# A change to a kernel

A Trainium2 kernel in raw Bass. Each change is traced through the code before it is run; then its result is given, and at the end why.

## The inputs

From the reference program:

~~~python
kernel_name = 'mk_gps_d1_gnn_r16_032e58'
~~~

The reference program's inputs, by name, type and shape:

~~~text
x: float32 [3125, 256]
src: int32 [103125]
dst: int32 [103125]
edge_type_8: int32 [103125]
L0_gnn_weights: float32 [3, 8, 256, 256]
L0_gnn_roots: float32 [3, 256, 256]
L0_gnn_biases: float32 [3, 256]
L0_mix_W_qkv: float32 [256, 384]
L0_mix_W_out: float32 [128, 256]
L0_mix_b_out: float32 [256]
L0_ffn_Wr: float32 [256, 8]
L0_ffn_br: float32 [8]
L0_ffn_ln_g: float32 [8, 256]
L0_ffn_ln_b: float32 [8, 256]
L0_ffn_W1: float32 [8, 256, 1024]
L0_ffn_b1: float32 [8, 1024]
L0_ffn_W2: float32 [8, 1024, 256]
L0_ffn_b2: float32 [8, 256]
~~~

## The kernel

This version passes the check below. Parts that the changes do not touch are left out, as marked.

~~~python
import concourse.bass as bass
from concourse import mybir
from contextlib import ExitStack
F32 = mybir.dt.float32
I32 = mybir.dt.int32
U32 = mybir.dt.uint32
ALU = mybir.AluOpType
ACT = mybir.ActivationFunctionType
AXX = mybir.AxisListType.X
P = 128
N_NODES, D = 3125, 256
KD = D // P
NT = -(-N_NODES // P)
NP = NT * P
LAST = N_NODES - (NT - 1) * P
TG = 5
NG = NT // TG
REL, LAYERS = 8, 3
EDGES = 103125
WIN = 64
GWIN = 400
# ... lines 22 to 31 left out
NO_NODE = 8192.0
HEADS, DH = 4, 32
HID = HEADS * DH
NCH = 8
# ... lines 36 to 45 stand in the diff
    with ctx:
        ctx.enter_context(nc.allow_non_contiguous_dma(reason="short bias and window columns"))
# ... lines 48 to 53 stand in the diff
        ident = sb("ident", [P, P])
        ones = sb("ones", [P, P])
        zcol = sb("zcol", [P, 1])
        iota_w = sb("iota_w", [P, GWIN])
        stats = sb("stats", [P, NT, 6])
        mv = sb("mv", [P, NT, 2])
# ... lines 60 to 65 stand in the diff
        def carve(n):
            a = arena[:, used[0]:used[0] + n]
            used[0] += n
            assert used[0] <= ARENA, used[0]
            return a
        idx_i = carve(EC * P).bitcast(I32)
# ... lines 72 to 99 left out
        used[0] = mark
# ... lines 101 to 103 left out
        ktok = carve(2 * P).rearrange("p (c n) -> p c n", c=2)
        nkmax = carve(1)
        ksum = carve(1)
        krec = carve(1)
# ... lines 108 to 136 stand in the diff
            var_made sd_made rstd_made xn_made xn_turned stage_full
# ... lines 138 to 150 stand in the diff
                return
            eng.wait_ge(S[s] if isinstance(s, str) else s, v)
        def wait_apart(eng, s, v):
            wait(eng, s, v)
            eng.nop(nofuse=True)
        def steps(eng, n, body):
            body(0)
            with eng.Fori(1, n) as i:
                body(i)
        def tile_of(a, t):
            return a[:, bass.ds(t, 1), :].rearrange("p o n -> p (o n)")
# ... lines 162 to 164 left out
        def _(sp):
            sp.dma_start(xtok[:, 0:NT - 1, :], x[0:(NT - 1) * P, :].rearrange("(t p) d -> p t d", p=P)).then_inc(S["x_in"], 16)
            sp.wait_ge(S["pads"], 1)
            sp.dma_start(xtok[0:LAST, NT - 1, :], x[(NT - 1) * P:N_NODES, :]).then_inc(S["x_in"], 16)
            def layer_weights(l):
                for k in range(KD):
# ... lines 171 to 176 stand in the diff
                sp.dma_start(e[:, 0:FULL_C, :], a[0:at0].rearrange("(c p l) -> p c l", p=P, l=P)).then_inc(S["edge_in"], 16)
                sp.dma_start(e[0:FULL_R, FULL_C, :], a[at0:at1].rearrange("(p l) -> p l", l=P)).then_inc(S["edge_in"], 16)
                sp.dma_start(e[FULL_R:FULL_R + 1, FULL_C, 0:REST], a[at1:EDGES].rearrange("(p l) -> p l", p=1)).then_inc(S["edge_in"], 16)
            sp.dma_start(wqkv_sb, wqkv.rearrange("(k p) n -> p k n", p=P)).then_inc(S["mixw_in"], 16)
            sp.dma_start(wout_sb, wout).then_inc(S["mixw_in"], 16)
            sp.dma_start(bout_sb[0:1, :], bout.rearrange("(o n) -> o n", o=1)).then_inc(S["mixw_in"], 16)
            for l in range(LAYERS):
                sp.dma_start(bias_g[:, l, :], gbias[l].rearrange("(k p) -> p k", p=P)).then_inc(S["gb_in"], 16)
            sp.wait_ge(S["edges_made"], 1)
            sp.dma_start(win_dram.rearrange("(c p) -> p c", p=P), e_wini).then_inc(S["win_out"], 16)
            sp.wait_ge(S["win_out"], 16)
            sp.dma_start(win_row[0:1, :], win_dram.rearrange("(o n) -> o n", o=1)).then_inc(S["win_in"], 16)
            for l in range(LAYERS):
                yd = y_dram[l % 2].rearrange("(t p r) d -> p t (r d)", p=P, r=REL)
                def store(t):
                    for c in range(4):
                        wait(sp, "y_act" if c % 2 == 0 else "y_dve", 2 * NT * l + 2 * t + c // 2 + 1)
                        sp.dma_start(yd[:, bass.ds(t, 1), c * 512:(c + 1) * 512].rearrange("p o n -> p (o n)"),
                                     ybuf[:, c, :]).then_inc(s_yst[c], 16)
                steps(sp, NT, store)
                if l + 1 < LAYERS:
                    sp.wait_ge(S["node_mm"], NT * (l + 1))
# ... lines 199 to 221 stand in the diff
            nc.gpsimd.memset(e_src, 0).then_inc(S["pads"], 1)
            nc.gpsimd.memset(e_typ, 0).then_inc(S["pads"], 1)
            nc.gpsimd.memset(e_dst, int(NO_NODE)).then_inc(S["pads"], 1)
# ... lines 225 to 232 stand in the diff
                for c in range(4):
                    pool.wait_ge(s_yst[c], 16 * NT * (l + 1))
                yd = y_dram[l % 2]
                def gather(i):
                    for h in range(2):
                        wait(pool, "ix_ready", 2 * STEPS * l + 2 * i + h + 1)
                        pool.nop(nofuse=True)
                        for j in range(h * HALF, h * HALF + HALF):
                            nc.gpsimd.indirect_dma_start(
# ... lines 242 to 247 stand in the diff
            nc.scalar.activation(rstd[:, :], mv[:, :, 1], ACT.Sqrt).then_inc(S["sd_made"], 1)
            for b, (o, n0, n1) in enumerate(((idx_i, 0, 4), (idx_i, 4, EC), (dloc, 0, 4), (dloc, 4, EC), (dabs, 0, 4), (dabs, 4, EC))):
                act.wait_ge(S["edge_turned"], b + 1)
                nc.scalar.copy(o[:, n0 * P:n1 * P], bank[b][:, 0:(n1 - n0) * P]).then_inc(S["edge_back"], 1)
            act.wait_ge(S["gb_in"], 16 * LAYERS)
            for l in range(LAYERS):
                if l > 0:
                    act.wait_ge(S["layer_done"], l)
                def node_out(i):
                    if l > 0:
                        for j in range(TG):
                            t = TG * i + j
                            wait_apart(act, "node_mm", NT * l + t + 1 - TG)
                            nc.scalar.activation(stage[:, j, :, :], hT_all[:, :, bass.ds(TOK * i + P * j, P)],
                                                 ACT.Relu).then_inc(S["stage_full"], 1)
                    else:
                        for j in range(TG):
                            t = TG * i + j
                            wait(act, "xn_turned", t + 1)
                            wait(act, "node_mm", t + 1 - TG)
                            nc.scalar.copy(stage[:, j, :, :], bank[6 + j % 2][:, 0:D].rearrange("p (k n) -> p k n", k=KD)).then_inc(S["stage_full"], 1)
# ... lines 269 to 279 left out
                if l == 0:
                    act.wait_ge(S["kmax_made"], 1)
                    nc.scalar.activation(kT[:, 0:N_NODES], kT[:, 0:N_NODES], ACT.Exp, bias=nkmax, accum_out=ksum).then_inc(S["kexp_made"], 1)
                def ring(i):
                    for h in range(2):
                        wait(act, "tile_mm", ETILES * l + STEP * i + HALF * (h - 1))
                        nc.scalar.copy(idx_ring[:, h * HALF:(h + 1) * HALF],
                                       idx_i[:, bass.ds(STEP * i + h * HALF, HALF)]).then_inc(S["ix_ready"], 1)
                steps(act, STEPS, ring)
            act.wait_ge(S["layer_done"], LAYERS)
            def sigmoid(i):
                for j in range(TG):
                    wait_apart(act, "sg_turned", TG * i + j + 1 - TG)
                    nc.scalar.activation(yT[:, j, :, :], hT_all[:, :, bass.ds(TOK * i + P * j, P)], ACT.Sigmoid).then_inc(S["sg_made"], 1)
# ... lines 294 to 296 left out
            act.wait_ge(S["sg_turned"], NT)
            def y_back(i):
                for j in range(TG):
                    t = TG * i + j
                    wait(act, "y_turned", t + 1)
                    wait(act, "router_mm", t + 1 - TG)
                    nc.scalar.copy(yT[:, j, :, :], bank[j % 2][:, 0:D].rearrange("p (k n) -> p k n", k=KD)).then_inc(S["y_out"], 1)
# ... lines 304 to 328 stand in the diff
            def link(ins):
                chain[0] += 1
                ins.then_inc(S["chain_v"], 1)
                dve.wait_ge(S["chain_v"], chain[0])
            def fence():
                link(nc.vector.memset(zcol[:, :], 0.0))
            def row_stats(rows):
                with dve.Fori(0, NT) as t:
                    nc.vector.bn_stats(tile_of(stats, t), tile_of(rows, t))
                fence()
                for t in range(NT):
# ... lines 340 to 346 stand in the diff
            link(nc.vector.tensor_copy(e_dstf, e_dst))
            nc.vector.scalar_tensor_tensor(out=e_idx, in0=e_src, scalar=float(REL), in1=e_typ, op0=ALU.mult, op1=ALU.add)
            link(nc.vector.tensor_reduce(out=e_win, in_=e_dstf, op=ALU.min, axis=AXX))
            link(nc.vector.tensor_scalar(e_win, e_win, float(NP - WIN), None, ALU.min))
            nc.vector.tensor_copy(e_wini, e_win).then_inc(S["edges_made"], 1)
            link(nc.vector.tensor_tensor(e_loc, e_dstf, e_win.unsqueeze(2).to_broadcast([P, EC, P]), ALU.subtract))
# ... lines 353 to 355 left out
            nc.vector.tensor_reduce(out=e_viol, in_=e_in.rearrange("p c n -> p (c n)"), op=ALU.add, axis=AXX).then_inc(S["edges_made"], 1)
# ... lines 357 to 360 left out
            for l in range(LAYERS):
                def node_out(i):
                    if l == 0:
                        for j in range(TG):
                            t = TG * i + j
                            wait(dve, "xn_turned", t + 1 - TG)
                            nc.vector.tensor_scalar(xnt[:, j, :], tile_of(xtok, t), mv[:, bass.ds(t, 1), 0],
                                                    rstd[:, bass.ds(t, 1)], ALU.subtract, ALU.mult).then_inc(S["xn_made"], 1)
# ... lines 369 to 380 left out
                if l == 0:
# ... lines 382 to 391 left out
                    for h in range(HEADS):
                        r = slice(h * DH, (h + 1) * DH)
                        last = nc.vector.tensor_copy(ctxT[r, r], bank[2][r, r])
# ... lines 395 to 404 left out
                with dve.If(outside < 1):
# ... lines 406 to 413 left out
                    def adds(i):
                        _, wins = nc.values_load_multi_w_load_instructions(
                            win_row[0:1, bass.ds(STEP * i, STEP)], engines=(dve.engine,), min_val=0, max_val=NP - WIN,
                            skip_runtime_bounds_check_because="clamped when they were made")
                        for h in range(2):
                            for j in range(h * HALF, h * HALF + HALF):
# ... lines 420 to 423 left out
                                nc.vector.tensor_tensor(a, a, bank[j % 2][:, 0:KD * WIN].rearrange("p (k n) -> p k n", k=KD),
                                                        ALU.add).then_inc(S["tile_add"], 1)
# ... lines 426 to 428 left out
                with dve.Else():
                    with dve.Fori(0, ETILES) as n:
                        nc.vector.tensor_copy(gcol[:, 0:1], dabs[:, bass.ds(n, 1)]).then_inc(S["gen_hot"], 1)
                        with dve.Fori(0, NGW) as v:
                            g = (n + ETILES * l) * NGW + v
                            dve.wait_ge(S["gen_hot"], (n + ETILES * l) * (2 * NGW + 1) + v * 2 + 1)
                            nc.vector.tensor_scalar(ghot, iota_w[:, :], gcol[:, 0:1], None, ALU.is_equal).then_inc(S["gen_hot"], 1)
                            dve.wait_ge(S["gen_hot"], (n + ETILES * l) * (2 * NGW + 1) + v * 2 + 2)
                            nc.vector.tensor_scalar(gcol[:, 0:1], gcol[:, 0:1], float(-GWIN), None, ALU.add).then_inc(S["gen_hot"], 1)
                            dve.wait_ge(S["gen_mm"], g + 1)
                            for k in range(KD):
                                a = hT_all[:, k, bass.ds(v * GWIN, GWIN)]
# ... lines 441 to 446 stand in the diff
                    wait(dve, "sg_turned", t + 1)
                    nc.vector.tensor_tensor(tile_of(xtok, t), tile_of(xtok, t), bank[j % 2][:, 0:D], ALU.add).then_inc(S["sg_add"], 1)
            steps(dve, NG, gnn_add)
            dve.wait_ge(S["sg_add"], NT)
            row_stats(xtok)
            dve.wait_ge(S["sd_made"], 2)
            link(nc.vector.reciprocal(rstd[:, :], rstd[:, :]))
            def normed(i, j, s, slot_free):
                t = TG * i + j
                wait(dve, s, slot_free)
                return nc.vector.tensor_scalar(ytok[:, j, :], tile_of(xtok, t), mv[:, bass.ds(t, 1), 0],
                                               rstd[:, bass.ds(t, 1)], ALU.subtract, ALU.mult)
            def y_rows(i):
                for j in range(TG):
                    wait(dve, "y_stats", TG * i + j + 1 - TG)
                    normed(i, j, "y_turned", TG * i + j + 1 - TG).then_inc(S["y_made"], 1)
                for j in range(TG):
                    t = TG * i + j
                    wait(dve, "y_made", t + 1)
                    nc.vector.bn_stats(tile_of(stats, t), ytok[:, j, :]).then_inc(S["y_stats"], 1)
            steps(dve, NG, y_rows)
            fence()
            for t in range(NT):
                nc.vector.bn_aggr(mv2[:, t, :], stats[:, t, :])
            fence()
            nc.vector.tensor_scalar(mv2[:, :, 1], mv2[:, :, 1], EPS, None, ALU.add).then_inc(S["var_made"], 1)
# ... lines 473 to 485 stand in the diff
            dve.wait_ge(S["router_mm"], NT)
            link(nc.vector.tensor_copy(lg, bank[5][:, 0:NT * EXP].rearrange("p (t e) -> p t e", t=NT)))
            link(nc.vector.tensor_reduce(out=rmax, in_=lg, op=ALU.max, axis=AXX))
            nc.vector.tensor_tensor(lg, lg, bc(rmax), ALU.subtract).then_inc(S["router_in"], 1)
            dve.wait_ge(S["router_exp"], 1)
            link(nc.vector.tensor_reduce(out=rsum, in_=pr, op=ALU.add, axis=AXX))
            link(nc.vector.reciprocal(rrec, rsum))
            link(nc.vector.tensor_tensor(pr, pr, bc(rrec), ALU.mult))
            for t in range(NT):
                last = nc.vector.max(top[:, t, :], pr[:, t, :])
            link(last)
            for t in range(NT):
                last = nc.vector.max_index(topi[:, t, :], top[:, t, :], pr[:, t, :])
            link(last)
            link(nc.vector.tensor_copy(topf, topi))
            link(nc.vector.tensor_tensor(rsum, top[:, :, 0], top[:, :, 1], ALU.add))
# ... lines 502 to 549 stand in the diff
                    m = nc.tensor.transpose(bank[b][:, (c - n0) * P:(c - n0 + 1) * P], a[:, c, :], ident[:, :])
                m.then_inc(S["edge_turned"], 1)
            pe.wait_ge(S["edges_made"], 3)
            nc.tensor.matmul(bank[6][:, 0:1], ones[:, :], e_viol, start=True, stop=True).then_inc(S["viol_sum"], 1)
# ... lines 554 to 646 left out
            def gnn_turn(i):
                for j in range(TG):
                    t = TG * i + j
                    wait(pe, "sg_made", t + 1)
                    wait(pe, "sg_add", t if j == 0 else t - 1)
                    for k in range(KD):
                        m = nc.tensor.transpose(bank[j % 2][:, k * P:(k + 1) * P], yT[:, j, k, :], ident[:, :])
                    m.then_inc(S["sg_turned"], 1)
            steps(pe, NG, gnn_turn)
            pe.wait_ge(S["sg_add"], NT)
            pe.wait_ge(S["ffw_in"], 16 * FFW)
            def router(i):
                for j in range(TG):
                    t = TG * i + j
                    wait(pe, "y_made", t + 1)
                    wait(pe, "y_out", t if j == 0 else t - 1)
                    for k in range(KD):
                        m = nc.tensor.transpose(bank[j % 2][:, k * P:(k + 1) * P], ytok[:, j, k * P:(k + 1) * P], ident[:, :])
                    m.then_inc(S["y_turned"], 1)
                for j in range(TG):
                    t = TG * i + j
                    wait(pe, "y_out", t + 1)
                    o = bank[5][:, bass.ds(t * EXP, EXP)]
                    for k in range(KD):
# ... lines 671 to 739 stand in the diff
def kernel(**inputs):
    import numpy as _np
    import concourse.bacc as _bacc
# ... lines 743 to 754 left out
~~~

## The check

Each version is built for the chip and then run in the instruction-level simulator with its race detector on. The run must end, and the outputs must be finite and agree with the reference within bounds. A version can fail by a data race, a semaphore race, a deadlock, NaN or inf, wrong values, a read of memory that it has not written, or a refusal by the build. The simulator fills memory that was never written with NaN and refuses most reads of bytes that still belong to an earlier tile. The race detector takes semaphore waits and drains, with what follows from them, as order. Queue order serves between TensorE's matmuls and transposes, except in the row-tile case below; on another engine it does not order a compute instruction's write after an earlier compute instruction's read, whatever the distance. It also counts as data races, when nothing orders them, two engines on one PSUM bank and 32-partition quadrant, reads included; two matmuls from different row tiles of one tiling mode into one bank and quadrant; and two Pool instructions in which different Q7 cores both read or both write the same 16 partitions, the cores being counted from each operand's start partition. A wait on an engine's compute instruction covers its earlier compute instructions. Most reads of SBUF or PSUM bytes last written under another tensor's name are refused, padding included.

## Change 1, to the kernel above

~~~diff
--- before.py
+++ after.py
@@ -36,10 +36,14 @@
 EXP, HF = 8, 1024
 HC = HF // P
 TOK = TG * P
-HTOK = TOK // 2
+TOPK = 2
+SLOT_T = (TOPK * N_NODES + EXP * (P - 1)) // P
+SLOT_T += SLOT_T % 2
+SLOTS = SLOT_T * P
+XS_T = SLOT_T + 2
 EPS = 1e-5
-ARENA = 37500
-FFW = 3 * EXP + 3
+ARENA = 38300
+FFW = 2 * EXP + 3
 def gps_layer(nc, x, src, dst, etype, gw, groots, gbias, wqkv, wout, bout,
               Wr, br, ln_g, ln_b, W1, b1, W2, b2, out):
     ctx = ExitStack()
@@ -48,6 +52,9 @@
         def sb(name, shape, dt=F32):
             return ctx.enter_context(nc.sbuf_tensor(name, shape, dt))
         y_dram = [nc.dram_tensor(f"y_dram{i}", (NP * REL, D), F32).ap() for i in range(2)]
+        xs_dram = nc.dram_tensor("xs_dram", (XS_T * P, D), F32).ap()
+        ys_dram = nc.dram_tensor("ys_dram", (XS_T * P, D), F32).ap()
+        b1_dram = nc.dram_tensor("b1_dram", (EXP, HF), F32).ap()
         win_dram = nc.dram_tensor("win_dram", (EC * P,), I32).ap()
         xtok = sb("xtok", [P, NT, D])
         hT_all = sb("hT_all", [P, KD, NP])
@@ -60,6 +67,11 @@
         rstd = sb("rstd", [P, NT])
         mv2 = sb("mv2", [P, NT, 2])
         rstd2 = sb("rstd2", [P, NT])
+        zrow = sb("zrow", [P, D])
+        tri = sb("tri", [P, P])
+        node_in = sb("node_in", [P, NT])
+        pad_pos = sb("pad_pos", [P, TOPK, NT])
+        pos = sb("pos", [P, TOPK, NT], I32)
         flag = sb("flag", [P, 1], I32)
         arena = sb("arena", [P, ARENA])
         used = [0]
@@ -108,29 +120,49 @@
         ctxT = carve(P)
         mctx = carve(D)
         used[0] = 0
-        w1s = [carve(KD * HF).rearrange("p (k n) -> p k n", k=KD) for _ in range(2)]
-        w2s = [carve(HC * D).rearrange("p (k n) -> p k n", k=HC) for _ in range(2)]
-        hid = [carve(HC * HTOK).rearrange("p (k n) -> p k n", k=HC) for _ in range(2)]
+        w2a = carve(EXP * HC * D).rearrange("p (q e n) -> p q (e n)", e=EXP, q=HC)
+        w1a = carve(EXP * KD * HF).rearrange("p (k e n) -> p k (e n)", e=EXP, k=KD)
         gcols = carve(EXP * KD).rearrange("p (e k) -> p e k", e=EXP)
         bcols = carve(EXP * KD).rearrange("p (e k) -> p e k", e=EXP)
-        b1cols = carve(EXP * HC).rearrange("p (e k) -> p e k", e=EXP)
-        b1fold = carve(2 * HC).rearrange("p (s k) -> p s k", s=2)
+        bsel = carve(EXP * KD * EXP).rearrange("p (e k f) -> p e k f", e=EXP, k=KD)
+        b1_sb = carve(HF)
+        xnt_b1 = b1_sb
         wr_sb = carve(KD * EXP).rearrange("p (k n) -> p k n", k=KD)
         br_sb = carve(EXP)
-        b2_sb = carve(D)
         lg = carve(NT * EXP).rearrange("p (t e) -> p t e", t=NT)
         pr = carve(NT * EXP).rearrange("p (t e) -> p t e", t=NT)
-        gate = carve(NT * EXP).rearrange("p (t e) -> p t e", t=NT)
-        hit = carve(NT * EXP).rearrange("p (t e) -> p t e", t=NT)
+        hit = [carve(NT * EXP).rearrange("p (t e) -> p t e", t=NT) for _ in range(TOPK)]
+        chosen = carve(NT * EXP).rearrange("p (t e) -> p t e", t=NT)
         top = carve(NT * 8).rearrange("p (t e) -> p t e", t=NT)
         topi = carve(NT * 8).bitcast(U32).rearrange("p (t e) -> p t e", t=NT)
-        topf = carve(NT * 8).rearrange("p (t e) -> p t e", t=NT)
+        topf = pr
         rmax = carve(NT)
         rsum = carve(NT)
         rrec = carve(NT)
-        gateT = carve(2 * P).rearrange("p (c n) -> p c n", c=2)
+        cnt_i = carve(EXP).bitcast(I32)
+        ntl = carve(EXP)
+        tend = carve(EXP)
+        sbase = carve(EXP)
+        slot_exp = carve(XS_T).bitcast(I32)
+        slot_expf = carve(XS_T)
+        spos = carve(NT)
         ytok = carve(TG * D).rearrange("p (c n) -> p c n", c=TG)
         yT = carve(TG * KD * P).rearrange("p (c k n) -> p c k n", c=TG, k=KD)
+        used[0] -= TG * KD * P
+        before = carve(NT * EXP).rearrange("p (t e) -> p t e", t=NT)
+        tile_cnt = carve(EXP * NT).rearrange("p (e t) -> p e t", t=NT)
+        upto = carve(EXP * NT).rearrange("p (e t) -> p e t", t=NT)
+        past = carve(XS_T * EXP).rearrange("p (s e) -> p s e", s=XS_T)
+        xrow = hT_all[:, :, :].rearrange("p k n -> p (k n)").rearrange("p (t d) -> p t d", d=D)
+        hflat = hT_all[:, :, :].rearrange("p k n -> p (k n)")
+        hrow = hflat[:, 0:HF]
+        hTq = hflat[:, HF:2 * HF].rearrange("p (q n) -> p q n", q=HC)
+        b1t = [hflat[:, (2 + i) * HF:(3 + i) * HF] for i in range(2)]
+        b2t = [hflat[:, 4 * HF + i * D:4 * HF + (i + 1) * D] for i in range(2)]
+        xs = [ytok[:, i, :] for i in range(2)]
+        orow = [ytok[:, 2 + i, :] for i in range(2)]
+        xsT = [yT[:, i, :, :] for i in range(2)]
+        back = [w2a[:, q, 0:TG * D].rearrange("p (j d) -> p j d", j=TG) for q in range(4)]
         bank = [ctx.enter_context(nc.psum_tensor(f"bank{i}", [P, 512], F32)) for i in range(8)]
         names = """x_in edge_in gb_in wrel_in mixw_in ffw_in win_out win_in out_st
             const pads edges_made edge_turned edge_back viol_sum flag_set
@@ -138,13 +170,18 @@
             y_mm y_act y_dve node_mm root_out qkv_out
             ix_ready tile_mm hot_ready tile_add gen_hot gen_mm gen_add layer_done
             kmax_made kexp_made k_turned k_out ctx_mm ctx_out mctx_mm mctx_out mix_mm mix_add
-            sg_made sg_turned sg_add y_made y_stats y_turned y_out xn2_made xn2_turned xn2_out
-            router_mm router_in router_exp gates_made gate_turned gate_out b2_mm b2_add
-            fold_w fold_mm fold_b hid_mm hid_act out_mm out_acc chain_v chain_p""".split()
+            sg_made sg_turned sg_add y_made y_stats y_turned y_out xn2_made
+            router_mm router_in router_exp b1_mm b1_out b1_st sel_made sel_mm slots_made w_scaled bsel_made zero_st
+            scat_st xs_turned xs_back hid_mm hid_pre hid_act hid_turned hid_back_v hid_back_s out_mm out_back
+            combined chain_v""".split()
         S = {n: ctx.enter_context(nc.semaphore(n)) for n in names}
         s_gath = [ctx.enter_context(nc.semaphore(f"gath{j}")) for j in range(STEP)]
         s_yst = [ctx.enter_context(nc.semaphore(f"y_stored{c}")) for c in range(4)]
-        s_w = [ctx.enter_context(nc.semaphore(f"expert_in{c}")) for c in range(2)]
+        s_wexp = [ctx.enter_context(nc.semaphore(f"w{c}_in")) for c in (1, 2)]
+        s_xs = [ctx.enter_context(nc.semaphore(f"xs_in{c}")) for c in range(2)]
+        s_bias = [ctx.enter_context(nc.semaphore(f"bias_in{c}")) for c in range(2)]
+        s_ys = [ctx.enter_context(nc.semaphore(f"ys_out{c}")) for c in range(2)]
+        s_back = [ctx.enter_context(nc.semaphore(f"back_in{c}")) for c in range(4)]
         block = ctx.enter_context(nc.Block())
         def wait(eng, s, v):
             if isinstance(v, int) and v <= 0:
@@ -171,6 +208,9 @@
                     sp.dma_start(wrel[:, k, :].rearrange("p (r n) -> p r n", r=REL), w_rel[l][:, k]).then_inc(S["wrel_in"], 16)
                 sp.dma_start(wroot, w_root[l]).then_inc(S["wrel_in"], 16)
             layer_weights(0)
+            sp.wait_ge(S["const"], 8)
+            sp.dma_start(xs_dram.rearrange("(t p) d -> p t d", p=P), zrow[:, :].unsqueeze(1).to_broadcast([P, XS_T, D])).then_inc(S["zero_st"], 16)
+            sp.dma_start(ys_dram[SLOTS:XS_T * P, :].rearrange("(t p) d -> p t d", p=P), zrow[:, :].unsqueeze(1).to_broadcast([P, TOPK, D])).then_inc(S["zero_st"], 16)
             sp.wait_ge(S["pads"], 4)
             at0, at1 = FULL_C * P * P, FULL_C * P * P + FULL_R * P
             for a, e in ((src, e_src), (dst, e_dst), (etype, e_typ)):
@@ -199,23 +239,59 @@
                     layer_weights(l + 1)
             for c in range(4):
                 sp.wait_ge(s_yst[c], 16 * NT * LAYERS)
-            sp.wait_ge(S["layer_done"], LAYERS)
-            for a, b in ((gcols, ln_g.rearrange("e (k p) -> p e k", p=P)), (bcols, ln_b.rearrange("e (k p) -> p e k", p=P)),
-                         (b1cols, b1.rearrange("e (k p) -> p e k", p=P))):
+            sp.wait_ge(S["node_mm"], NT * LAYERS)
+            for k in range(KD):
+                sp.dma_start(w1a[:, k, :].rearrange("p (e n) -> p e n", e=EXP),
+                             W1.rearrange("e (k p) n -> k p e n", p=P)[k]).then_inc(s_wexp[0], 16)
+            for a, b in ((gcols, ln_g.rearrange("e (k p) -> p e k", p=P)), (bcols, ln_b.rearrange("e (k p) -> p e k", p=P))):
                 for e in range(EXP):
                     sp.dma_start(a[:, e, :], b[:, e, :]).then_inc(S["ffw_in"], 16)
             sp.dma_start(wr_sb, Wr.rearrange("(k p) n -> p k n", p=P)).then_inc(S["ffw_in"], 16)
             sp.dma_start(br_sb[0:1, :], br.rearrange("(o n) -> o n", o=1)).then_inc(S["ffw_in"], 16)
-            sp.dma_start(b2_sb[0:EXP, :], b2).then_inc(S["ffw_in"], 16)
-            for e in range(EXP):
-                if e >= 2:
-                    sp.wait_ge(S["out_acc"], NT * (e - 1))
-                sp.dma_start(w1s[e % 2], W1[e].rearrange("(k p) n -> p k n", p=P)).then_inc(s_w[e % 2], 16)
-                sp.dma_start(w2s[e % 2], W2[e].rearrange("(k p) n -> p k n", p=P)).then_inc(s_w[e % 2], 16)
-            sp.wait_ge(S["out_acc"], NT * EXP)
-            sp.dma_start(out[0:(NT - 1) * P, :].rearrange("(t p) d -> p t d", p=P), xtok[:, 0:NT - 1, :]).then_inc(S["out_st"], 16)
-            sp.dma_start(out[(NT - 1) * P:N_NODES, :], xtok[0:LAST, NT - 1, :]).then_inc(S["out_st"], 16)
-            sp.wait_ge(S["out_st"], 32)
+            sp.dma_start(b1_sb[0:EXP, :], b1).then_inc(S["ffw_in"], 16)
+            sp.wait_ge(S["layer_done"], LAYERS)
+            for q in range(HC):
+                sp.dma_start(w2a[:, q, :].rearrange("p (e n) -> p e n", e=EXP),
+                             W2.rearrange("e (q p) n -> q p e n", p=P)[q]).then_inc(s_wexp[1], 16)
+            sp.wait_ge(S["b1_out"], 2)
+            sp.dma_start(b1_dram, xnt_b1[0:EXP, :]).then_inc(S["b1_st"], 16)
+            sp.wait_ge(S["b1_st"], 16)
+            sp.wait_ge(S["slots_made"], 2)
+            sp.wait_ge(S["scat_st"], 16 * TOPK * NT)
+            def load_rows(s, c):
+                sp.dma_start(xs[c], xs_dram.rearrange("(t p) d -> p t d", p=P)[:, bass.ds(s, 1), :].rearrange("p o d -> p (o d)")).then_inc(s_xs[c], 16)
+            def load_bias(s, c):
+                e = sp.value_load(slot_exp[0:1, bass.ds(s, 1)], min_val=0, max_val=EXP - 1)
+                sp.dma_start(b1t[c], b1_dram[bass.ds(e, 1), :].to_broadcast([P, HF])).then_inc(s_bias[c], 16)
+                sp.dma_start(b2t[c], b2[bass.ds(e, 1), :].to_broadcast([P, D])).then_inc(s_bias[c], 16)
+            for c in range(2):
+                load_rows(c, c)
+                load_bias(c, c)
+            def feed(i):
+                for c in range(2):
+                    s = 2 * i + c
+                    sp.wait_ge(S["xs_turned"], s + 1)
+                    load_rows(s + 2, c)
+                for c in range(2):
+                    s = 2 * i + c
+                    sp.wait_ge(S["out_back"], s + 1)
+                    sp.dma_start(ys_dram[0:SLOTS, :].rearrange("(t p) d -> p t d", p=P)[:, bass.ds(s, 1), :].rearrange("p o d -> p (o d)"), orow[c]).then_inc(s_ys[c], 16)
+                    load_bias(s + 2, c)
+            feed(0)
+            with sp.Fori(1, SLOT_T // 2) as i:
+                feed(i)
+            for c in range(2):
+                sp.wait_ge(s_ys[c], 16 * (SLOT_T // 2))
+                sp.wait_ge(s_xs[c], 16 * (SLOT_T // 2 + 1))
+                sp.wait_ge(s_bias[c], 32 * (SLOT_T // 2 + 1))
+            for g in range(NG):
+                sp.wait_ge(S["combined"], TOPK * TG * (g + 1))
+                if g < NG - 1:
+                    sp.dma_start(out[g * TOK:(g + 1) * TOK, :].rearrange("(t p) d -> p t d", p=P), xtok[:, g * TG:(g + 1) * TG, :]).then_inc(S["out_st"], 16)
+                else:
+                    sp.dma_start(out[g * TOK:(NT - 1) * P, :].rearrange("(t p) d -> p t d", p=P), xtok[:, g * TG:NT - 1, :]).then_inc(S["out_st"], 16)
+                    sp.dma_start(out[(NT - 1) * P:N_NODES, :], xtok[0:LAST, NT - 1, :]).then_inc(S["out_st"], 16)
+            sp.wait_ge(S["out_st"], 16 * (NG + 1))
         @block.gpsimd
         def _(pool):
             nc.gpsimd.memset(xtok[:, NT - 1, :], 0.0).then_inc(S["pads"], 1)
@@ -225,8 +301,14 @@
             nc.gpsimd.memset(ones[:, :], 1.0).then_inc(S["const"], 1)
             nc.gpsimd.iota(iota_w[:, :], [[1, GWIN]], base=0, channel_multiplier=0,
                            allow_small_or_imprecise_dtypes=True).then_inc(S["const"], 1)
+            nc.gpsimd.memset(zrow[:, :], 0.0).then_inc(S["const"], 1)
+            nc.gpsimd.memset(tri[:, :], 1.0).then_inc(S["const"], 1)
+            nc.gpsimd.iota(pad_pos[:, 0, :], [[P, NT]], base=0, channel_multiplier=1,
+                           allow_small_or_imprecise_dtypes=True).then_inc(S["const"], 1)
             nc.gpsimd.memset(ident[:, :], 0.0).then_inc(S["const"], 1)
-            pool.wait_ge(S["const"], 3)
+            pool.wait_ge(S["const"], 6)
+            nc.gpsimd.affine_select(out=tri[:, :], in_=tri[:, :], compare_op=ALU.is_gt, fill=0.0, base=0,
+                                    pattern=[[1, P]], channel_multiplier=-1).then_inc(S["const"], 1)
             nc.gpsimd.affine_select(out=ident[:, :], in_=ident[:, :], compare_op=ALU.not_equal, fill=1.0, base=0,
                                     pattern=[[-1, P]], channel_multiplier=1).then_inc(S["const"], 1)
             for l in range(LAYERS):
@@ -242,6 +324,22 @@
                                 out=gath[:, j, :], out_offset=None, in_=yd,
                                 in_offset=bass.IndirectOffsetOnAxis(ap=idx_ring[:, j:j + 1], axis=0)).then_inc(s_gath[j], 16)
                 steps(pool, STEPS, gather)
+            pool.wait_ge(S["zero_st"], 32)
+            pool.wait_ge(S["slots_made"], 1)
+            for t in range(NT):
+                for c in range(TOPK):
+                    nc.gpsimd.indirect_dma_start(out=xs_dram, out_offset=bass.IndirectOffsetOnAxis(ap=pos[:, c, t:t + 1], axis=0),
+                                                 in_=xrow[:, t, :], in_offset=None).then_inc(S["scat_st"], 16)
+            for c in range(2):
+                pool.wait_ge(s_ys[c], 16 * (SLOT_T // 2))
+            for g in range(NG):
+                for c in range(TOPK):
+                    b = (2 * g + c) % 4
+                    if g >= 2:
+                        pool.wait_ge(S["combined"], TOPK * TG * (g - 1))
+                    for j in range(TG):
+                        nc.gpsimd.indirect_dma_start(out=back[b][:, j, :], out_offset=None, in_=ys_dram,
+                                                     in_offset=bass.IndirectOffsetOnAxis(ap=pos[:, c, g * TG + j:g * TG + j + 1], axis=0)).then_inc(s_back[b], 16)
         @block.scalar
         def _(act):
             act.wait_ge(S["var_made"], 1)
@@ -304,25 +402,29 @@
             steps(act, NG, y_back)
             act.wait_ge(S["var_made"], 3)
             nc.scalar.activation(rstd2[:, :], mv2[:, :, 1], ACT.Sqrt).then_inc(S["sd_made"], 1)
-            def xn2_back(i):
-                for j in range(TG):
-                    wait(act, "xn2_turned", TG * i + j + 1)
-                    nc.scalar.copy(hT_all[:, :, bass.ds(TOK * i + P * j, P)],
-                                   bank[j % 2][:, 0:D].rearrange("p (k n) -> p k n", k=KD)).then_inc(S["xn2_out"], 1)
-            steps(act, NG, xn2_back)
             act.wait_ge(S["router_in"], 1)
             nc.scalar.activation(pr, lg, ACT.Exp).then_inc(S["router_exp"], 1)
+            act.wait_ge(S["b1_mm"], 1)
             for e in range(EXP):
-                act.wait_ge(S["fold_b"], e + 1)
-                base = e * NG * 2 * HC
-                def gelu(i):
+                nc.scalar.activation(w1a[:, 1, e * HF:(e + 1) * HF], w1a[:, 1, e * HF:(e + 1) * HF], ACT.Copy,
+                                     scale=gcols[:, e, 1:2]).then_inc(S["w_scaled"], 1)
+            def rows_back(n, c):
+                act.wait_ge(S["xs_turned"], n + 1)
+                nc.scalar.copy(xsT[c], bank[0][:, 0:D].rearrange("p (k n) -> p k n", k=KD)).then_inc(S["xs_back"], 1)
+            rows_back(0, 0)
+            rows_back(1, 1)
+            def slot(i):
+                for c in range(2):
+                    s = 2 * i + c
                     for h in range(2):
-                        wait(act, "out_mm", NT * e + TG * i - TG + (3 if h == 0 else TG))
-                        for q in range(HC):
-                            wait(act, "hid_mm", base + i * 2 * HC + h * HC + q + 1)
-                            nc.scalar.activation(hid[h][:, q, :], bank[q % 3][:, 0:HTOK], ACT.Gelu,
-                                                 bias=b1fold[:, e % 2, q:q + 1]).then_inc(S["hid_act"], 1)
-                steps(act, NG, gelu)
+                        act.wait_ge(S["hid_pre"], 2 * s + h + 1)
+                        nc.scalar.activation(hrow[:, h * 512:(h + 1) * 512], hrow[:, h * 512:(h + 1) * 512], ACT.Gelu).then_inc(S["hid_act"], 1)
+                    act.wait_ge(S["hid_turned"], 2 * s + 2)
+                    nc.scalar.copy(hTq[:, HC // 2:HC, :], bank[4][:, :].rearrange("p (q n) -> p q n", q=HC // 2)).then_inc(S["hid_back_s"], 1)
+                    rows_back(s + 2, c)
+            slot(0)
+            with act.Fori(1, SLOT_T // 2) as i:
+                slot(i)
         @block.vector
         def _(dve):
             chain = [0]
@@ -340,7 +442,12 @@
                     nc.vector.bn_aggr(mv[:, t, :], stats[:, t, :])
                 fence()
                 nc.vector.tensor_scalar(mv[:, :, 1], mv[:, :, 1], EPS, None, ALU.add).then_inc(S["var_made"], 1)
-            dve.wait_ge(S["const"], 4)
+            dve.wait_ge(S["const"], 8)
+            link(nc.vector.tensor_scalar(node_in[:, :], pad_pos[:, 0, :], float(N_NODES), None, ALU.is_lt))
+            link(nc.vector.tensor_scalar(rstd2[:, :], node_in[:, :], -1.0, 1.0, ALU.mult, ALU.add))
+            link(nc.vector.tensor_scalar(pad_pos[:, 1, :], pad_pos[:, 0, :], float(SLOTS + P - (NT - 1) * P), None, ALU.add))
+            link(nc.vector.tensor_scalar(pad_pos[:, 0, :], pad_pos[:, 0, :], float(SLOTS - (NT - 1) * P), None, ALU.add))
+            link(nc.vector.tensor_tensor(pad_pos[:, :, :], pad_pos[:, :, :], rstd2[:, :].unsqueeze(1).to_broadcast([P, TOPK, NT]), ALU.mult))
             dve.wait_ge(S["x_in"], 32)
             row_stats(xtok)
             dve.wait_ge(S["edge_in"], 9 * 16)
@@ -441,6 +548,11 @@
                                 nc.vector.tensor_tensor(a, a, bank[k][:, 0:GWIN], ALU.add).then_inc(S["gen_add"], 1)
                             dve.wait_ge(S["gen_add"], (g + 1) * KD)
                 nc.vector.memset(zcol[:, :], 0.0).then_inc(S["layer_done"], 1)
+            dve.wait_ge(S["ffw_in"], 16 * FFW)
+            link(nc.vector.memset(bsel, 0.0))
+            for e in range(EXP):
+                last = nc.vector.tensor_copy(bsel[:, e, :, e], bcols[:, e, :])
+            last.then_inc(S["bsel_made"], 1)
             def gnn_add(i):
                 for j in range(TG):
                     t = TG * i + j
@@ -473,13 +585,16 @@
             dve.wait_ge(S["sd_made"], 3)
             link(nc.vector.reciprocal(rstd2[:, :], rstd2[:, :]))
             dve.wait_ge(S["y_turned"], NT)
+            dve.wait_ge(S["y_stats"], NT)
+            dve.wait_ge(S["sg_turned"], NT)
             def xn2_rows(i):
                 for j in range(TG):
-                    normed(i, j, "xn2_turned", TG * i + j + 1 - TG).then_inc(S["y_made"], 1)
+                    wait(dve, "xn2_made", TG * i + j + 1 - TG)
+                    normed(i, j, "y_turned", 0).then_inc(S["y_made"], 1)
                 for j in range(TG):
                     t = TG * i + j
                     wait(dve, "y_made", NT + t + 1)
-                    nc.vector.tensor_scalar(ytok[:, j, :], ytok[:, j, :], mv2[:, bass.ds(t, 1), 0],
+                    nc.vector.tensor_scalar(tile_of(xrow, t), ytok[:, j, :], mv2[:, bass.ds(t, 1), 0],
                                             rstd2[:, bass.ds(t, 1)], ALU.subtract, ALU.mult).then_inc(S["xn2_made"], 1)
             steps(dve, NG, xn2_rows)
             bc = lambda a: a.unsqueeze(2).to_broadcast([P, NT, EXP])
@@ -502,48 +617,73 @@
             link(nc.vector.reciprocal(rrec, rsum))
             link(nc.vector.tensor_tensor(top[:, :, 0:2], top[:, :, 0:2], rrec.unsqueeze(2).to_broadcast([P, NT, 2]), ALU.mult))
             eid = iota_w[:, 0:EXP].unsqueeze(1).to_broadcast([P, NT, EXP])
-            link(nc.vector.tensor_tensor(gate, eid, bc(topf[:, :, 0]), ALU.is_equal))
-            link(nc.vector.tensor_tensor(gate, gate, bc(top[:, :, 0]), ALU.mult))
-            link(nc.vector.tensor_tensor(hit, eid, bc(topf[:, :, 1]), ALU.is_equal))
-            link(nc.vector.tensor_tensor(hit, hit, bc(top[:, :, 1]), ALU.mult))
-            nc.vector.tensor_tensor(gate, gate, hit, ALU.add).then_inc(S["gates_made"], 1)
-            for t in range(NT):
-                dve.wait_ge(S["gate_turned"], t + 1)
-                if t >= 2:
-                    dve.wait_ge(S["b2_mm"], t - 1)
-                nc.vector.tensor_copy(gateT[0:EXP, t % 2, :], bank[t % 2][0:EXP, 0:P]).then_inc(S["gate_out"], 1)
-                dve.wait_ge(S["b2_mm"], t + 1)
-                nc.vector.tensor_tensor(xtok[:, t, :], xtok[:, t, :], bank[2 + t % 2][:, 0:D], ALU.add).then_inc(S["b2_add"], 1)
-            def fold(e):
-                dve.wait_ge(s_w[e % 2], 32 * (e // 2 + 1))
-                dve.wait_ge(S["fold_mm"], e + 1)
-                if e >= 2:
-                    dve.wait_ge(S["hid_act"], (e - 1) * NG * 2 * HC)
-                for k in range(KD):
-                    nc.vector.tensor_scalar(w1s[e % 2][:, k, :], w1s[e % 2][:, k, :], gcols[:, e, k:k + 1], None,
-                                            ALU.mult).then_inc(S["fold_w"], 1)
-                nc.vector.tensor_tensor(b1fold[:, e % 2, :], b1cols[:, e, :], bank[6][:, 0:HC], ALU.add).then_inc(S["fold_b"], 1)
-            dve.wait_ge(S["ffw_in"], 16 * FFW)
-            dve.wait_ge(S["b2_add"], NT)
-            fold(0)
+            real = bc(node_in[:, :])
+            for c in range(TOPK):
+                link(nc.vector.tensor_tensor(hit[c], eid, bc(topf[:, :, c]), ALU.is_equal))
+            link(nc.vector.tensor_tensor(chosen, hit[0], hit[1], ALU.add))
+            nc.vector.tensor_tensor(chosen, chosen, real, ALU.mult).then_inc(S["sel_made"], 1)
+            dve.wait_ge(S["sel_mm"], 2)
+            link(nc.vector.tensor_copy(before, bank[6][:, 0:NT * EXP].rearrange("p (t e) -> p t e", t=NT)))
+            link(nc.vector.tensor_copy(tile_cnt, bank[7][:, 0:NT * EXP].rearrange("p (t e) -> p e t", t=NT)))
             for e in range(EXP):
-                def accumulate(i):
+                last = nc.vector.tensor_tensor_scan(upto[:, e, :], ones[:, 0:NT], tile_cnt[:, e, :], 0.0, ALU.mult, ALU.add)
+            link(last)
+            link(nc.vector.tensor_scalar(cnt_i, upto[:, :, NT - 1], float(P - 1), None, ALU.add))
+            link(nc.vector.tensor_scalar(cnt_i, cnt_i, 7, None, ALU.arith_shift_right))
+            link(nc.vector.tensor_copy(ntl, cnt_i))
+            link(nc.vector.tensor_tensor_scan(tend, ones[:, 0:EXP], ntl, 0.0, ALU.mult, ALU.add))
+            link(nc.vector.tensor_tensor(sbase, tend, ntl, ALU.subtract))
+            link(nc.vector.tensor_scalar(sbase, sbase, float(P), None, ALU.mult))
+            link(nc.vector.tensor_tensor(upto, upto, tile_cnt, ALU.subtract))
+            link(nc.vector.tensor_tensor(upto, upto, sbase.unsqueeze(2).to_broadcast([P, EXP, NT]), ALU.add))
+            link(nc.vector.tensor_tensor(before, before, upto.rearrange("p e t -> p t e"), ALU.add))
+            for c in range(TOPK):
+                link(nc.vector.tensor_tensor(lg, hit[c], before, ALU.mult))
+                link(nc.vector.tensor_reduce(out=spos, in_=lg, op=ALU.add, axis=AXX))
+                link(nc.vector.tensor_tensor(spos, spos, node_in[:, :], ALU.mult))
+                ins = nc.vector.tensor_tensor(pos[:, c, :], spos, pad_pos[:, c, :], ALU.add)
+                link(ins) if c == 0 else ins.then_inc(S["slots_made"], 1)
+            link(nc.vector.tensor_tensor(past, iota_w[:, 0:XS_T].unsqueeze(2).to_broadcast([P, XS_T, EXP]),
+                                         tend.unsqueeze(1).to_broadcast([P, XS_T, EXP]), ALU.is_ge))
+            link(nc.vector.tensor_reduce(out=slot_expf, in_=past, op=ALU.add, axis=AXX))
+            nc.vector.tensor_scalar(slot_exp, slot_expf, float(EXP - 1), None, ALU.min).then_inc(S["slots_made"], 1)
+            dve.wait_ge(S["b1_mm"], 1)
+            for h in range(2):
+                nc.vector.tensor_copy(xnt_b1[0:EXP, h * 512:(h + 1) * 512], bank[3 + h][0:EXP, :]).then_inc(S["b1_out"], 1)
+            for e in range(EXP):
+                nc.vector.tensor_scalar(w1a[:, 0, e * HF:(e + 1) * HF], w1a[:, 0, e * HF:(e + 1) * HF], gcols[:, e, 0:1], None,
+                                        ALU.mult).then_inc(S["w_scaled"], 1)
+            def slot(i):
+                for c in range(2):
+                    s = 2 * i + c
+                    wait(dve, "hid_turned", 2 * s)
+                    dve.wait_ge(s_bias[c], i * 32 + 32)
+                    for h in range(2):
+                        dve.wait_ge(S["hid_mm"], 2 * s + h + 1)
+                        nc.vector.tensor_tensor(hrow[:, h * 512:(h + 1) * 512], bank[1 + h][:, :], b1t[c][:, h * 512:(h + 1) * 512],
+                                                ALU.add).then_inc(S["hid_pre"], 1)
+                    dve.wait_ge(S["hid_turned"], 2 * s + 1)
+                    nc.vector.tensor_copy(hTq[:, 0:HC // 2, :], bank[3][:, :].rearrange("p (q n) -> p q n", q=HC // 2)).then_inc(S["hid_back_v"], 1)
+                    dve.wait_ge(S["out_mm"], s + 1)
+                    wait(dve, s_ys[c], i * 16)
+                    nc.vector.tensor_tensor(orow[c], bank[5 + c][:, 0:D], b2t[c], ALU.add).then_inc(S["out_back"], 1)
+            dve.wait_ge(S["scat_st"], 16 * TOPK * NT)
+            slot(0)
+            with dve.Fori(1, SLOT_T // 2) as i:
+                slot(i)
+            for g in range(NG):
+                for c in range(TOPK):
+                    b = (2 * g + c) % 4
+                    dve.wait_ge(s_back[b], 16 * TG * ((2 * g + c) // 4 + 1))
+                    if c:
+                        dve.wait_ge(S["combined"], TG * (2 * g + 1))
                     for j in range(TG):
-                        t = TG * i + j
-                        wait(dve, "out_mm", NT * e + t + 1)
-                        if e:
-                            wait(dve, "out_acc", NT * (e - 1) + t + 1)
-                        nc.vector.scalar_tensor_tensor(out=tile_of(xtok, t), in0=bank[3 + j % 3][:, 0:D],
-                                                       scalar=gate[:, bass.ds(t, 1), e], in1=tile_of(xtok, t),
-                                                       op0=ALU.mult, op1=ALU.add).then_inc(S["out_acc"], 1)
-                accumulate(0)
-                if e + 1 < EXP:
-                    fold(e + 1)
-                with dve.Fori(1, NG) as i:
-                    accumulate(i)
+                        t = g * TG + j
+                        nc.vector.scalar_tensor_tensor(out=xtok[:, t, :], in0=back[b][:, j, :], scalar=top[:, t, c:c + 1],
+                                                       in1=xtok[:, t, :], op0=ALU.mult, op1=ALU.add).then_inc(S["combined"], 1)
         @block.tensor
         def _(pe):
-            pe.wait_ge(S["const"], 4)
+            pe.wait_ge(S["const"], 8)
             pe.wait_ge(S["edges_made"], 2)
             for b, (a, n0, n1) in enumerate(((e_idx, 0, 4), (e_idx, 4, EC), (e_loc, 0, 4), (e_loc, 4, EC), (e_dstf, 0, 4), (e_dstf, 4, EC))):
                 for c in range(n0, n1):
@@ -671,69 +811,68 @@
                         nc.tensor.matmul(o, yT[:, j, k, :], wr_sb[:, k, :], start=k == 0, stop=False)
                     nc.tensor.matmul(o, ones[0:1, :], br_sb[0:1, :], start=False, stop=True).then_inc(S["router_mm"], 1)
             steps(pe, NG, router)
-            def xn2_turn(i):
-                for j in range(TG):
-                    t = TG * i + j
-                    wait(pe, "xn2_made", t + 1)
-                    wait(pe, "xn2_out", t if j == 0 else t - 1)
+            pe.wait_ge(s_wexp[0], 16 * KD)
+            pe.wait_ge(S["bsel_made"], 1)
+            for h in range(2):
+                for e in range(EXP):
                     for k in range(KD):
-                        m = nc.tensor.transpose(bank[j % 2][:, k * P:(k + 1) * P], ytok[:, j, k * P:(k + 1) * P], ident[:, :])
-                    m.then_inc(S["xn2_turned"], 1)
-            pe.wait_ge(S["y_out"], NT)
-            steps(pe, NG, xn2_turn)
-            pe.wait_ge(S["gates_made"], 1)
-            pe.wait_ge(S["xn2_out"], NT)
-            for t in range(NT):
-                if t >= 2:
-                    pe.wait_ge(S["b2_add"], t - 1)
-                nc.tensor.transpose(bank[t % 2][0:EXP, 0:P], gate[:, t, :], ident[:, :]).then_inc(S["gate_turned"], 1)
-                pe.wait_ge(S["gate_out"], t + 1)
-                nc.tensor.matmul(bank[2 + t % 2][:, 0:D], gateT[0:EXP, t % 2, :], b2_sb[0:EXP, :], start=True, stop=True).then_inc(S["b2_mm"], 1)
-            pe.wait_ge(S["b2_add"], NT)
-            def fold(e):
-                pe.wait_ge(s_w[e % 2], 32 * (e // 2 + 1))
-                if e >= 1:
-                    pe.wait_ge(S["fold_b"], e)
-                for q in range(HC):
+                        nc.tensor.matmul(bank[3 + h][0:EXP, :], bsel[:, e, k, :], w1a[:, k, e * HF + h * 512:e * HF + (h + 1) * 512],
+                                         start=e == 0 and k == 0, stop=False)
+                m = nc.tensor.matmul(bank[3 + h][0:EXP, :], ident[0:EXP, 0:EXP], b1_sb[0:EXP, h * 512:(h + 1) * 512],
+                                     start=False, stop=True)
+            m.then_inc(S["b1_mm"], 1)
+            pe.wait_ge(S["sel_made"], 1)
+            flat = chosen.rearrange("p t e -> p (t e)")
+            nc.tensor.matmul(bank[6][:, 0:NT * EXP], tri[:, :], flat, start=True, stop=True).then_inc(S["sel_mm"], 1)
+            nc.tensor.matmul(bank[7][:, 0:NT * EXP], ones[:, :], flat, start=True, stop=True).then_inc(S["sel_mm"], 1)
+            def turn_rows(s, c):
+                wait(pe, "xs_back", s)
+                pe.wait_ge(s_xs[c], 16 * (s // 2 + 1) if isinstance(s, int) else 0)
+                for k in range(KD):
+                    m = nc.tensor.transpose(bank[0][:, k * P:(k + 1) * P], xs[c][:, k * P:(k + 1) * P], ident[:, :])
+                m.then_inc(S["xs_turned"], 1)
+            def hidden(s, c):
+                e = pe.value_load(slot_exp[0:1, bass.ds(s, 1)], min_val=0, max_val=EXP - 1)
+                pe.wait_ge(S["xs_back"], s + 1)
+                for h in range(2):
+                    wait(pe, "hid_pre", 2 * s + h - 1)
                     for k in range(KD):
-                        m = nc.tensor.matmul(bank[6][:, q:q + 1], w1s[e % 2][:, k, q * P:(q + 1) * P], bcols[:, e, k:k + 1],
+                        m = nc.tensor.matmul(bank[1 + h][:, :], xsT[c][:, k, :], w1a[:, k, bass.ds(e * HF + h * 512, 512)],
                                              start=k == 0, stop=k == KD - 1)
-                m.then_inc(S["fold_mm"], 1)
-            fold(0)
-            tiles_of = ((0, 1, 2), (3, 4))
-            for e in range(EXP):
-                pe.wait_ge(S["fold_w"], KD * (e + 1))
-                def experts(i):
+                    m.then_inc(S["hid_mm"], 1)
+            def slot(i):
+                for c in range(2):
+                    s = 2 * i + c
                     for h in range(2):
-                        for q in range(HC):
-                            n = (e * NG * 2 + h) * HC + q + i * 2 * HC
-                            wait(pe, "hid_act", n - 1 if q < 2 else n - 2)
-                            for k in range(KD):
-                                m = nc.tensor.matmul(bank[q % 3][:, 0:HTOK], w1s[e % 2][:, k, q * P:(q + 1) * P],
-                                                     hT_all[:, k, bass.ds(TOK * i + HTOK * h, HTOK)], start=k == 0, stop=k == KD - 1)
-                            m.then_inc(S["hid_mm"], 1)
-                    for j in range(TG):
-                        n = NT * e + TG * i + j
-                        wait(pe, "hid_act", (e * NG * 2 + (1 if j < 2 else 2)) * HC + i * 2 * HC)
-                        wait(pe, "out_acc", n - 1 if j < 2 else n - 2)
-                        segs = token_parts(j)
-                        for q in range(HC):
-                            for (h, a, b, r) in segs:
-                                m = nc.tensor.matmul(bank[3 + j % 3][r:r + b - a, 0:D], hid[h][:, q, a:b], w2s[e % 2][:, q, :],
-                                                     start=q == 0, stop=q == HC - 1)
-                        m.then_inc(S["out_mm"], 1)
-                experts(0)
-                if e + 1 < EXP:
-                    fold(e + 1)
-                with pe.Fori(1, NG) as i:
-                    experts(i)
-def token_parts(j):
-    a, b = j * P, (j + 1) * P
-    if b <= HTOK:
-        return [(0, a, b, 0)]
-    if a >= HTOK:
-        return [(1, a - HTOK, b - HTOK, 0)]
-    return [(0, a, HTOK, 0), (1, 0, b - HTOK, HTOK - a)]
+                        pe.wait_ge(S["hid_act"], 2 * s + h + 1)
+                        wait(pe, "hid_back_s" if h else "hid_back_v", s)
+                        for q in range(HC // 2):
+                            m = nc.tensor.transpose(bank[3 + h][:, q * P:(q + 1) * P], hrow[:, h * 512 + q * P:h * 512 + (q + 1) * P], ident[:, :])
+                        m.then_inc(S["hid_turned"], 1)
+                    hidden(s + 1, 1 - c)
+                    pe.wait_ge(S["xs_back"], s + 2)
+                    pe.wait_ge(s_xs[c], i * 16 + 32)
+                    for k in range(KD):
+                        m = nc.tensor.transpose(bank[0][:, k * P:(k + 1) * P], xs[c][:, k * P:(k + 1) * P], ident[:, :])
+                    m.then_inc(S["xs_turned"], 1)
+                    e = pe.value_load(slot_exp[0:1, bass.ds(s, 1)], min_val=0, max_val=EXP - 1)
+                    pe.wait_ge(S["hid_back_v"], s + 1)
+                    pe.wait_ge(S["hid_back_s"], s + 1)
+                    wait(pe, "out_back", s - 1)
+                    for q in range(HC):
+                        m = nc.tensor.matmul(bank[5 + c][:, 0:D], hTq[:, q, :], w2a[:, q, bass.ds(e * D, D)],
+                                             start=q == 0, stop=q == HC - 1)
+                    m.then_inc(S["out_mm"], 1)
+            pe.wait_ge(S["slots_made"], 2)
+            pe.wait_ge(S["w_scaled"], 2 * EXP)
+            pe.wait_ge(S["b1_out"], 2)
+            pe.wait_ge(s_wexp[1], 16 * HC)
+            turn_rows(0, 0)
+            turn_rows(1, 1)
+            hidden(0, 0)
+            slot(0)
+            with pe.Fori(1, SLOT_T // 2) as i:
+                slot(i)
 _INS = ["x", "src", "dst", "edge_type_8", "L0_gnn_weights", "L0_gnn_roots", "L0_gnn_biases", "L0_mix_W_qkv",
         "L0_mix_W_out", "L0_mix_b_out", "L0_ffn_Wr", "L0_ffn_br", "L0_ffn_ln_g", "L0_ffn_ln_b",
         "L0_ffn_W1", "L0_ffn_b1", "L0_ffn_W2", "L0_ffn_b2"]
~~~

### Trace

1. Hunks in order.
- Constants: TOPK=2; SLOT_T=(6250+8·127)//128=56, even; SLOTS=7168; XS_T=58; ARENA 38300; FFW=19.
- New DRAM xs_dram, ys_dram, b1_dram; new SBUF zrow, tri, node_in, pad_pos, pos.
- Arena recarved: w2a, w1a, bsel, b1_sb/xnt_b1, routing tables; views onto hT_all (xrow, hrow, hTq, b1t, b2t), ytok (xs, orow), yT (xsT) and w2a (back).
- Semaphores renamed and added.
- SP: zero stores, early W1 load, W2, b1 round trip, feed loop, grouped output.
- Pool: const goes to 8, then scatter and gather.
- ACT: W1 scaling, gelu, PSUM evacuations. DVE: pad positions, bsel, slots, slot loop, combine. PE: b1 matmul, counts, slot loop.

2. Space. Arena words: w2a 16384, w1a 16384, gcols and bcols 32, bsel 128, b1_sb 1024, giving 33952. wr_sb and br_sb give 33976. lg, pr, two hits, chosen, top, topi add 1400: 35376. rmax, rsum, rrec: 35451. Four expert rows: 35483. slot_exp, slot_expf, spos: 35624. ytok 36904, yT 38184, below 38300. The rewind puts 200·3+464=1064 words inside yT's 1280. Bytes per partition: arena 153200, xtok and hT_all 51200, ident and ones 1024, zcol and flag 8, iota_w 1600, stats/mv/rstd/mv2/rstd2 1200, zrow 1024, tri 512, node_in/pad_pos/pos 500: 210268. The Trainium skill (SBUF) gives about 208 KiB usable, 212992. It fits by about 2,500, with room for rounding on seventeen tensors.

3. Constants. Pool increments const for ones, iota_w, zrow, tri, pad_pos and ident (6), waits 6, then two affine_selects reach 8. DVE, PE and SP wait 8. SP's new wait sits before the edge loads, yet Pool needs nothing from SP to get there. No cycle.

4. Are pad rows disjoint? Node n=3125..3199 gives pos0=7168+n−3072, i.e. 7221..7295, and pos1 is 128 higher, up to 7423, the last row of 58·128. node_in masks them out of `chosen` and `spos`. tri keeps m−k>0, so `before` counts earlier partitions; bank 7 gives tile counts. `upto` inclusive feeds cnt, (cnt+127)>>7 gives tiles, then `upto` is made exclusive and gets sbase. Every real index is unique, and at most 56 tiles are used. The scatter never repeats a row, which the DMA page's warning demands.

5. Routing order on DVE. Same-queue write-after-read on DVE needs a wait or an explicit drain. `topf = pr`: max_index reading pr is linked before the copy. lg and spos are rewritten for c=1 after linked readers; c=0's pos add is itself linked. `before` lands on yT, read by the router matmuls; `dve.wait_ge(S["router_mm"], NT)` precedes. `past` is read before the second slots_made, and ACT writes xsT only after xs_turned, which PE issues after slots_made 2. Closed.

6. xn2 into hT_all. Readers of hT_all are the sigmoids; `dve.wait_ge(S["sg_turned"], NT)` closes that. ytok rewrites: y_stats NT and y_turned NT precede, later trips use xn2_made t+1−TG. The integer 0 given to `normed` makes `wait` return.

7. Loads and counts. ffw_in: 8+8+1+1+1=19. s_wexp[0] two DMAs, 16·KD; s_wexp[1] eight, 16·HC. W1 is now loaded on node_mm ≥ 75 and all y stores, before layer_done, into words 16384 to 32767. Does the edge phase use these words? The carves deciding this are left out; the printed lines show no overlap.

8. b1 fold. PE waits bsel_made and W1; ffw_in was waited before the router. The groups in bank 3 and 4 start once (e=0,k=0) and end with ident[0:8,0:8] times b1_sb, K=8. w1a is still unscaled: ACT (k=1) and DVE (k=0) both wait b1_mm. xnt_b1 overwrites b1_sb after b1_mm. gcols reach ACT through PE's ffw_in wait. PE needs w_scaled 16, the full total of both engines, so mixing does not matter. A Copy ACTIVATE with a per-partition scale is func(scale·in), which the Trainium skill (ScalarE) allows.

9. PE/ACT/DVE slot loop, s=0. turn_rows(0), turn_rows(1) after xs_back 1; hidden(0) writes banks 1, 2. DVE adds b1t, hid_pre 1, 2; ACT gelus hrow in place; PE turns into bank 3 and 4 (b1_out 2 waited). hidden(1) waits xs_back 2 and hid_pre 1, 2, so banks 1 and 2 were read. Row turn for s=2 waits xs_back 2 and s_xs[0] 32. out_mm then writes bank 5 after hid_back_v 1 and hid_back_s 1.
Middle s=20: hrow is rewritten on hid_turned 40 (slot 19 turned); hid_back counts 20 guard banks 3 and 4; hTq's left half is guarded by DVE's earlier out_mm 20, its right half by hid_turned 42, which follows out_mm of slot 19 on PE. Bank 5 waits out_back 19, the reader of slot 18.
Last s=55: hidden(56) waits xs_back 57 and hid_pre 111, 112, all reachable; slot_exp index 56 <58. Row turn 57 waits s_xs[1] 27·16+32=464=16·29. ACT's last rows_back(57) waits xs_turned 58, supplied.

10. xsT reuse: rows_back(s+2) writes xsT[c] after xs_turned s+3, issued on PE after hidden(s). xs reuse: load s+2 waits xs_turned s+1. Ordered.

11. SP feed, deadlock? feed(i) needs xs_turned 2i+2, produced in PE slot 2i−1, and out_back 2i+1, 2i+2. PE slot 2i needs rows 2i+2, loaded at feed(i)'s start after out_back 2i. DVE slot 2i+2 needs bias loaded after out_back 2i+1. No ring. In-flight sharing: s_xs[c], s_ys[c] carry one DMA at a time; s_bias[c] two, waited in full at 32(i+1), with the next pair issued after out_back. Totals 29, 28 and 29 match.

12. hT_all views: hrow and b1t fall on xrow, the scatter's source. DVE and SP both wait scat_st 800, the full count. xs_dram was zeroed first and Pool waits zero_st 32, so untouched slots read zero, not NaN.

13. Combine. Pool gathers after s_ys 16·28 twice, so every out_mm has finished with w2a before `back` overwrites it; ys_dram pad rows were zeroed. Buffer b=(2g+c)%4 is reused for g≥2 on combined 10(g−1): g=2 waits 10, all of g=0. DVE waits 80 per use: g=2,c=0 is 160. c=1 waits combined 5(2g+1), ordering xtok's second add. Output waits 10(g+1); out_st 6·16=96. All agree.

14. Operands: arithmetic shift on int32 with immediate 7; scans at partition 0; transposes are fp32 into unit-step runs; PE dynamic slice tops out at 8192. Nothing illegal seen. slot_exp is capped at 7.

15. Weighing: no fault was found in printed lines. The riskiest access is W1's early load into the arena during the last edge phase, ordered only by `sp.wait_ge(S["node_mm"], NT * LAYERS)` and the s_yst waits, with the deciding carves unseen; among fully visible ones, hrow over xrow is closed by `dve.wait_ge(S["scat_st"], 16 * TOPK * NT)`. The forecast is a pass, with residual risk of a data race.

Verdict before the run: it passes the check (chance of passing: 73 in 100).

### Result

The version passed the check.

## Why change 1 passed

A near version failed with a data race:

~~~text
RaceCondition: Single-core race (core 0)
WRITE(xs_dram) without proper synchronization with prior op WRITE(xs_dram) that updates scat_st to 784, but this WRITE only waited on scat_st >= 0. Both are SDMA packets (numbered per (queue, engine) ring, over the whole run, in the order their producers registered them): prior is packet #2478 on SWDGE queue 0 (qPoolDynamic) engine 5; current is packet #2479 on SWDGE queue 0 (qPoolDynamic) engine 5: same ring (engine 5), but no packet from #2478 up to (not including) #2479 carries DMB or WB, and a bit on the later packet itself orders nothing before it. Remedy: DMB or WB on the earlier packet  [cut]
[cut]
~~~

From that version to this one (the hunks that bear on the fault; one other is left out):

~~~diff
--- before.py
+++ after.py
@@ -54,5 +54,5 @@
         y_dram = [nc.dram_tensor(f"y_dram{i}", (NP * REL, D), F32).ap() for i in range(2)]
         xs_dram = nc.dram_tensor("xs_dram", (XS_T * P, D), F32).ap()
-        ys_dram = nc.dram_tensor("ys_dram", (SLOTS + P, D), F32).ap()
+        ys_dram = nc.dram_tensor("ys_dram", (XS_T * P, D), F32).ap()
         b1_dram = nc.dram_tensor("b1_dram", (EXP, HF), F32).ap()
         win_dram = nc.dram_tensor("win_dram", (EC * P,), I32).ap()
@@ -71,5 +71,5 @@
         tri = sb("tri", [P, P])
         node_in = sb("node_in", [P, NT])
-        pad_pos = sb("pad_pos", [P, NT])
+        pad_pos = sb("pad_pos", [P, TOPK, NT])
         pos = sb("pos", [P, TOPK, NT], I32)
         flag = sb("flag", [P, 1], I32)
@@ -211,4 +211,5 @@
             sp.wait_ge(S["const"], 8)
             sp.dma_start(xs_dram.rearrange("(t p) d -> p t d", p=P), zrow[:, :].unsqueeze(1).to_broadcast([P, XS_T, D])).then_inc(S["zero_st"], 16)
+            sp.dma_start(ys_dram[SLOTS:XS_T * P, :].rearrange("(t p) d -> p t d", p=P), zrow[:, :].unsqueeze(1).to_broadcast([P, TOPK, D])).then_inc(S["zero_st"], 16)
             sp.wait_ge(S["pads"], 4)
             at0, at1 = FULL_C * P * P, FULL_C * P * P + FULL_R * P
@@ -324,5 +325,5 @@
                                 in_offset=bass.IndirectOffsetOnAxis(ap=idx_ring[:, j:j + 1], axis=0)).then_inc(s_gath[j], 16)
                 steps(pool, STEPS, gather)
-            pool.wait_ge(S["zero_st"], 16)
+            pool.wait_ge(S["zero_st"], 32)
             pool.wait_ge(S["slots_made"], 1)
             for t in range(NT):
@@ -443,8 +444,9 @@
                 nc.vector.tensor_scalar(mv[:, :, 1], mv[:, :, 1], EPS, None, ALU.add).then_inc(S["var_made"], 1)
             dve.wait_ge(S["const"], 8)
-            link(nc.vector.tensor_scalar(node_in[:, :], pad_pos[:, :], float(N_NODES), None, ALU.is_lt))
-            link(nc.vector.tensor_scalar(pad_pos[:, :], pad_pos[:, :], float(SLOTS - (NT - 1) * P), None, ALU.add))
+            link(nc.vector.tensor_scalar(node_in[:, :], pad_pos[:, 0, :], float(N_NODES), None, ALU.is_lt))
             link(nc.vector.tensor_scalar(rstd2[:, :], node_in[:, :], -1.0, 1.0, ALU.mult, ALU.add))
-            link(nc.vector.tensor_tensor(pad_pos[:, :], pad_pos[:, :], rstd2[:, :], ALU.mult))
+            link(nc.vector.tensor_scalar(pad_pos[:, 1, :], pad_pos[:, 0, :], float(SLOTS + P - (NT - 1) * P), None, ALU.add))
+            link(nc.vector.tensor_scalar(pad_pos[:, 0, :], pad_pos[:, 0, :], float(SLOTS - (NT - 1) * P), None, ALU.add))
+            link(nc.vector.tensor_tensor(pad_pos[:, :, :], pad_pos[:, :, :], rstd2[:, :].unsqueeze(1).to_broadcast([P, TOPK, NT]), ALU.mult))
             dve.wait_ge(S["x_in"], 32)
             row_stats(xtok)
@@ -640,5 +642,5 @@
                 link(nc.vector.tensor_reduce(out=spos, in_=lg, op=ALU.add, axis=AXX))
                 link(nc.vector.tensor_tensor(spos, spos, node_in[:, :], ALU.mult))
-                ins = nc.vector.tensor_tensor(pos[:, c, :], spos, pad_pos[:, :], ALU.add)
+                ins = nc.vector.tensor_tensor(pos[:, c, :], spos, pad_pos[:, c, :], ALU.add)
                 link(ins) if c == 0 else ins.then_inc(S["slots_made"], 1)
             link(nc.vector.tensor_tensor(past, iota_w[:, 0:XS_T].unsqueeze(2).to_broadcast([P, XS_T, EXP]),
~~~

The place most easily broken is the scatter into `xs_dram`: 50 indirect stores (25 tiles times `TOPK`) go out with no wait between them, so they are race-free only if no two name the same row. Real nodes get distinct slots from `before` and `upto`. The 75 pad rows of the last tile are masked out of both and get their row from `pad_pos` alone.

Here `pad_pos[:, 1, :]` is built with `float(SLOTS + P - (NT - 1) * P)`, so the two choices land 128 rows apart: 7221 to 7295 and 7349 to 7423, the last row of 58·128.

The near version had one `pad_pos` `[P, NT]`, added for both values of c. Both stores of tile 24 then wrote rows 7221 to 7295. Its message fits: the prior write brings `scat_st` to 784, which is 16·49, the 49th store (tile 24, c=0), and the current one is the 50th (c=1), on the same ring with no barrier. The rule comes from the message; the Trainium skill (DMA) likewise says two DMAs through the same engine are not ordered.

The gather now also reads rows 7349 to 7423 of `ys_dram`, so that tensor grew to `XS_T * P` rows; its tail, which holds both pad ranges, is zeroed, and Pool waits `zero_st` 32.

On a chip. No chip run of this version is shown, and a pass in the simulator leaves that open.

The trace in hindsight. The forecast was right. Step 4 decided it: it recounted both pad ranges and found every index unique, which is exactly what the near version lacked. It rested this on the DMA page's warning about an index repeated within one DMA; the repeat here would lie across two DMAs, where the unordered-DMA rule applies. Step 13 covered the zeroed tail rows of `ys_dram`. Step 2 is false in "room for rounding on seventeen tensors": the printed allocations it lists are arena, xtok, hT_all, ident, ones, zcol, iota_w, stats, mv, rstd, mv2, rstd2, zrow, tri, node_in, pad_pos, pos and flag, eighteen. Its 210268 bytes recount correctly. Step 7 rested on left-out carves for W1's early load; the pass settles that doubt for the simulator.

To carry over. When several scatters into one DRAM tensor are issued without waits between them, check that rows are distinct across all of them, masked padding rows included, and that any later gather finds the padding rows written.
